# A change to a kernel

A Trainium2 kernel in raw Bass. Each change is traced through the code before it is run; then its result is given, and at the end why.

## The inputs

The reference program's inputs, by name, type and shape:

~~~text
x: float32 [6250, 128]
src: int32 [206250]
dst: int32 [206250]
edge_attr_128: float32 [206250, 128]
L0_gnn_W_w: float32 [128, 128]
L0_gnn_W_b: float32 [128]
L0_gnn_a_w: float32 [256, 1]
L0_gnn_a_b: float32 [1]
L1_gnn_ln_gamma: float32 [128]
L1_gnn_ln_beta: float32 [128]
L1_gnn_phi_w1: float32 [128, 128]
L1_gnn_phi_b1: float32 [128]
L1_gnn_phi_w2: float32 [128, 128]
L1_gnn_phi_b2: float32 [128]
L1_gnn_theta_w: float32 [128, 128]
L1_gnn_theta_b: float32 [128]
L2_gnn_Wl: float32 [128, 128]
L2_gnn_bl: float32 [128]
L2_gnn_Wr: float32 [128, 128]
L2_gnn_br: float32 [128]
L3_gnn_W: float32 [128, 128]
L3_gnn_att_src: float32 [1, 4, 32]
L3_gnn_att_dst: float32 [1, 4, 32]
L3_gnn_bias: float32 [128]
~~~

## The kernel

This version passes the check below. Parts that the changes do not touch are left out, as marked.

~~~python
import concourse.bass as bass
from concourse import mybir
from contextlib import ExitStack
F32 = mybir.dt.float32
I32 = mybir.dt.int32
BF16 = mybir.dt.bfloat16
ALU = mybir.AluOpType
ACT = mybir.ActivationFunctionType
AX = mybir.AxisListType
ENG = mybir.EngineType
P = 128
N, E, D = 6250, 206250, 128
HEADS, HEAD_DIM = 4, 32
NB = -(-N // P)
# ... lines 15 to 17 left out
HALF = 16
PAIRS = HALF // 2
ET = 1616
E_LAST = E - (P - 1) * ET
NPAIR = -(-((E + NB * (2 * P - 1)) // (2 * P)) // (2 * PAIRS)) * 2 * PAIRS
NT = 2 * NPAIR
NH = NT // HALF
NTX = NT + 4 * HALF
SLOTS = NT * P
PAYC = NTX
W = 132
# ... lines 29 to 34 left out
BLOCK_RANGE = "block numbers are clamped to 0..NB-1 where they are made"
# ... lines 36 to 39 left out
class PhaseSemaphores:
    def __init__(self, nc):
        self.nc, self.taken = nc, []
    def __call__(self):
        self.taken.append(self.nc.alloc_semaphore(fresh("sem")))
# ... lines 45 to 49 left out
    def __init__(self, eng, sem, start=0):
        self.eng, self.sem, self.n, self.start = eng, sem, 0, start
    def link(self, ins):
        self.n += 1
        ins.then_inc(self.sem, 1)
        self.eng.wait_ge(self.sem, self.start + self.n)
# ... lines 56 to 59 left out
def gnn_kernel(nc, ins, out):
    es = ExitStack()
    sb = lambda shape, dt=F32: es.enter_context(nc.sbuf_tensor(fresh("buf"), shape, dt))
# ... lines 63 to 68 left out
    with es:
# ... lines 70 to 73 left out
        idx = sb([P, NTX], I32)
# ... lines 75 to 79 left out
        agg = sb([P, NB, W])
# ... lines 81 to 83 left out
        with nc.sbuf_tensor([P, NB, 1], F32) as a_src:
# ... lines 85 to 95 left out
        with nc.sbuf_tensor([P, NB, 2 * HEADS], F32) as seg:
# ... lines 97 to 100 left out
def sort_phase(nc, ins, x_sb, iota, ident, ones, pay_a, pay_b, blk_a, blk_b, listed):
    es = ExitStack()
    sb = lambda shape, dt=F32: es.enter_context(nc.sbuf_tensor(fresh("buf"), shape, dt))
    sem = PhaseSemaphores(nc)
    es.callback(sem.give_back)
    G = HALF // 2
    with es:
        src, dst, eno = sb([P, ET], I32), sb([P, ET], I32), sb([P, ET], I32)
        after = sb([P, ET], I32)
# ... lines 110 to 122 left out
        ps = es.enter_context(nc.psum_tensor(fresh("psum"), [P, 3, 512], F32))
        loaded, made, filled, dve_chain, pool_chain, counted, prefixed, ranked = (sem() for _ in range(8))
        staged, slot_free, out0, out1 = (sem() for _ in range(4))
        rank_a, rank_b, scattering, consts = sem(), sem(), sem(), sem()
        recorded, in_dram, ran, counted_falls, fell, run_known = (sem() for _ in range(6))
        assert PAYC % 4 == 0 and ET % (2 * G) == 0
        with nc.Block() as block:
            @block.sync
            def _(sp):
# ... lines 132 to 151 left out
                with sp.If(1 - scattered):
                    with sp.Fori(0, NPAIR // PAIRS) as i:
                        starts = nc.values_load_multi_w_load_instructions(
                            qfrom[0:1, bass.ds(i * PAIRS, PAIRS)], engines=[ENG.SP], min_val=0, max_val=E,
                            skip_runtime_bounds_check_because="the starts are clamped to 0..E where they are made")[1]
# ... lines 157 to 192 left out
            def _(act):
                n = ET // (2 * G)
                def stage(k):
# ... lines 196 to 319 left out
def load_order(nc, pay, idx, eid, loc):
    with (nc.sbuf_tensor([P, NTX, 4], I32) as rec, nc.semaphore() as loaded, nc.semaphore() as spread, nc.Block() as block):
# ... lines 322 to 335 left out
def load_order_by_dst(nc, pay, ones, blk, idx, loc, first):
    es = ExitStack()
    sb = lambda shape, dt=F32: es.enter_context(nc.sbuf_tensor(fresh("buf"), shape, dt))
    sem = lambda: es.enter_context(nc.semaphore(fresh("sem")))
    HP = NPAIR // 2
    assert HP <= 512
    with es:
        rec, blkf, pair_blk, place, valid, node = sb([P, NTX, 4], I32), sb([1, NPAIR]), sb([P, NPAIR]), sb([P, NT]), sb([P, NT]), sb([P, NT])
        ps = es.enter_context(nc.psum_tensor(fresh("psum"), [P, 2, 512], F32))
        loaded, floated, spread, dve_chain = (sem() for _ in range(4))
        with nc.Block() as block:
# ... lines 347 to 350 left out
            def _(pe):
                pe.wait_ge(floated, 1)
                for k in range(2):
                    last = nc.tensor.matmul(ps[:, k, 0:HP], ones[0:1, :], blkf[:, k * HP:(k + 1) * HP], start=True, stop=True)
# ... lines 355 to 402 left out
    return dict(stage=sb([P, KB, j, P]), hT=sb([P, j, P]), psT=es.enter_context(nc.psum_tensor(fresh("psum"), [P, j, 512], F32)),
                psO=es.enter_context(nc.psum_tensor(fresh("psum"), [P, 512], F32)), staged=sem(), transposed=sem(), turned=sem(),
                produced=sem(), consumed=sem(), j=j)
# ... lines 406 to 416 left out
                t = nc.tensor.transpose(m["psT"][:, j, 0:P], m["stage"][:, k, j, :], ident[:])
# ... lines 418 to 431 left out
def l0_nodes(nc, c, ins, a_src):
    es = ExitStack()
    sb = lambda shape, dt=F32: es.enter_context(nc.sbuf_tensor(fresh("buf"), shape, dt))
    sem = lambda: es.enter_context(nc.semaphore(fresh("sem")))
    tab = c["tab"]
    with es:
        tmp, st, m = sb([P, NB, D]), ln_buffers(sb, sem), mm_buffers(es, nc, sb, sem, 1)
        w, wb, aw = sb([D, D]), sb([P, D]), sb([P, 2, D])
        loaded, stats, dve_chain, tabled, stored, scored = (sem() for _ in range(6))
# ... lines 441 to 479 left out
def onehot(nc, c, oh, tile0):
    return nc.vector.tensor_tensor(oh, bc(c["iota"][:].unsqueeze(1), [P, HALF, P]),
                                   bc(c["loc"][:, bass.ds(tile0, HALF)].unsqueeze(2), [P, HALF, P]), ALU.is_equal)
# ... lines 483 to 485 left out
def pair_blocks(nc, engine, blk, i, h, ahead=0):
    return nc.values_load_multi_w_load_instructions(
        blk[0:1, bass.ds(i * (2 * PAIRS) + (h + ahead) * PAIRS, PAIRS)], engines=[engine], min_val=0, max_val=NB - 1,
        skip_runtime_bounds_check_because=BLOCK_RANGE)[1]
def sum_pairs(nc, ps, oh, rows, width):
    for q in range(PAIRS):
        for s in range(2):
            last = nc.tensor.matmul(ps[:, q // 3, (q % 3) * W:(q % 3) * W + width], oh[:, 2 * q + s, :], rows[:, 2 * q + s, 0:width],
# ... lines 494 to 500 left out
def turn_onehot(nc, c, oh, psT, sg):
    for t in range(4):
        last = nc.tensor.transpose(psT[:, sg % 2, t * P:(t + 1) * P], oh[:, 4 * sg + t, :], c["ident"][:])
    return last
def l0_edges(nc, c, ins, blk, a_src):
    es = ExitStack()
    sb = lambda shape, dt=F32: es.enter_context(nc.sbuf_tensor(fresh("buf"), shape, dt))
    sem = PhaseSemaphores(nc)
    es.callback(sem.give_back)
    agg = c["agg"]
    with es:
        stage, rows, oh = sb([P, 2, HALF], I32), sb([P, 2, HALF, W]), sb([P, 2, HALF, P])
# ... lines 513 to 515 left out
        psT = es.enter_context(nc.psum_tensor(fresh("psum"), [P, 2, 512], F32))
        psE = es.enter_context(nc.psum_tensor(fresh("psum"), [P, 512], F32))
        psM = es.enter_context(nc.psum_tensor(fresh("psum"), [P, 2, 512], F32))
        psA = es.enter_context(nc.psum_tensor(fresh("psum"), [P, 3, 512], F32))
        (loaded, staged, got0, got1, gathering, hot, ohT_ps, ohT_ready, expanded, maxed, max_turned, max_run, max_spread, newmax,
         weights, weighted, summed, scaled, added, dve_chain) = (sem() for _ in range(20))
        got = (got0, got1)
        DV = 6
        with nc.Block() as block:
# ... lines 525 to 539 left out
            def _(act):
# ... lines 541 to 546 left out
                def weigh(n, h):
                    act.wait_ge(newmax, n + 1)
                    nc.scalar.activation(p[:, h, :], e2[:], ACT.Exp, bias=negm[:])
                    nc.scalar.activation(fac[:, h:h + 1], mold[:], ACT.Exp, bias=negm[:]).then_inc(weights, 1)
# ... lines 551 to 564 left out
            def _(pe):
                def spread(n, h, blocks):
                    pe.wait_ge(hot, n + 1)
                    for sg in range(4):
                        if sg >= 2:
                            pe.wait_ge(ohT_ready, 4 * n + (sg - 1))
                        turn_onehot(nc, c, hot16[:, h], psT, sg).then_inc(ohT_ps, 1)
                        if sg >= 1:
                            expand(n, sg - 1, blocks)
                    expand(n, 3, blocks)
# ... lines 575 to 579 left out
                def expand(n, sg, blocks):
                    pe.wait_ge(ohT_ready, 4 * n + (sg + 1))
                    for t in range(4):
                        last = nc.tensor.matmul(psE[:, 4 * sg + t:4 * sg + t + 1], ohT[:, sg % 2, t * P:(t + 1) * P],
                                                flat(a_src[:, bass.ds(blocks[(4 * sg + t) // 2], 1), :]), start=True, stop=True)
                    last.then_inc(expanded, 1)
                b0 = nc.values_load_multi_w_load_instructions(blk[0:1, 0:PAIRS], engines=[ENG.PE], min_val=0, max_val=NB - 1,
                                                              skip_runtime_bounds_check_because=BLOCK_RANGE)[1]
                spread(0, 0, b0)
                maximum(0)
                with pe.Fori(0, NH // 2) as i:
                    for h in range(2):
                        blocks = pair_blocks(nc, ENG.PE, blk, i, h, 1)
# ... lines 593 to 599 left out
            def _(dve):
# ... lines 601 to 610 left out
                def weigh(n, h):
                    lp = Chain(dve, dve_chain, start=n * DV + 5)
                    dve.wait_ge(max_turned, n + 1)
                    lp.link(nc.vector.tensor_reduce(m1[:], psM[0:1, 0, 0:P], AX.X, ALU.max))
                    nc.vector.tensor_tensor(mrun[:], mrun[:], m1[:], ALU.max).then_inc(max_run, 1)
                    dve.wait_ge(max_spread, n + 1)
                    lp.link(nc.vector.tensor_scalar(mold[:], negm[:], -1.0, None, ALU.mult))
                    nc.vector.tensor_scalar(negm[:], psM[:, 1, 0:1], -1.0, None, ALU.mult).then_inc(newmax, 1)
                    dve.wait_ge(weights, n + 1)
                    nc.vector.tensor_tensor(oh[:, h], hot16[:, h], bc(p[:, h, :].unsqueeze(2), [P, HALF, P]), ALU.mult).then_inc(weighted, 1)
                    assert lp.n == DV - 4
# ... lines 622 to 630 left out
                with dve.Fori(0, NH // 2) as i:
                    for h in range(2):
                        scores(2 * i + (h + 1), 1 - h, 256 * i + 256 + 256 * h)
                        onehot(nc, c, hot16[:, h], half_of(i, h, 2)).then_inc(hot, 1)
                        blocks = pair_blocks(nc, ENG.DVE, blk, i, h)
# ... lines 636 to 639 left out
def l0_finish(nc, c):
    agg, x = c["agg"], c["x"]
    es = ExitStack()
    sb = lambda shape, dt=F32: es.enter_context(nc.sbuf_tensor(fresh("buf"), shape, dt))
    sem = lambda: es.enter_context(nc.semaphore(fresh("sem")))
    with es:
        z, zi = sb([P, 1]), sb([P, 1])
        ps = es.enter_context(nc.psum_tensor(fresh("psum"), [P, 512], F32))
        dve_chain, zed, total = sem(), sem(), sem()
# ... lines 649 to 660 left out
def store_phase(nc, x_sb, out):
    with nc.semaphore() as stored, nc.Block() as block:
# ... lines 663 to 671 left out
def l1_nodes(nc, c, ins, table1):
    es = ExitStack()
    sb = lambda shape, dt=F32: es.enter_context(nc.sbuf_tensor(fresh("buf"), shape, dt))
    sem = lambda: es.enter_context(nc.semaphore(fresh("sem")))
# ... lines 676 to 703 left out
def l1_edges(nc, c, ins, blk, table1):
    es = ExitStack()
    sb = lambda shape, dt=F32: es.enter_context(nc.sbuf_tensor(fresh("buf"), shape, dt))
    sem = PhaseSemaphores(nc)
    es.callback(sem.give_back)
    agg, tab, edges = c["agg"], c["tab"], ins["edge_attr_128"]
    G = 4 * P
    with es:
        stage, xn, ea, oh = sb([P, 2, 2, HALF], I32), sb([P, 2, HALF, D]), sb([P, 2, HALF, D]), sb([P, 2, HALF, P])
# ... lines 713 to 715 left out
        psX = es.enter_context(nc.psum_tensor(fresh("psum"), [P, 2, 512], F32))
        psS = es.enter_context(nc.psum_tensor(fresh("psum"), [P, 2, 512], F32))
        psA = es.enter_context(nc.psum_tensor(fresh("psum"), [P, 2, 512], F32))
        (loaded, staged, got0, got1, gathering, hot, ohT_ps, ohT_ready, expanded, partial, s_ready, s_act, sT_ps, sT_ready, h_ps,
         h_ready, theta_ps, biased, msg_ready, summed, added) = (sem() for _ in range(21))
        got = (got0, got1)
        with nc.Block() as block:
# ... lines 723 to 730 left out
            def _(pool):
                with pool.Fori(0, NH // 2) as i:
                    for h in range(2):
                        pool.wait_ge(staged, 2 * i + (h + 1))
                        pool.sem_inc(gathering, 1)
# ... lines 736 to 738 left out
            def _(act):
                act.wait_ge(loaded, 64)
                for h in range(2):
                    nc.scalar.copy(stage[:, h, 0], c["idx"][:, h * HALF:(h + 1) * HALF])
                    nc.scalar.copy(stage[:, h, 1], c["eid"][:, h * HALF:(h + 1) * HALF]).then_inc(staged, 1)
                with act.Fori(0, NH // 2) as i:
                    for h in range(2):
                        n4 = 8 * i + 4 * h
                        for g in range(4):
                            act.wait_ge(ohT_ps, 8 * i + (4 * h + g + 1))
                            if g >= 2:
                                act.wait_ge(expanded, 8 * i + (4 * h + g - 1))
                            nc.scalar.copy(ohT[:, g % 2], psH[:, g % 2]).then_inc(ohT_ready, 1)
# ... lines 752 to 754 left out
                        for g in range(4):
                            act.wait_ge(sT_ps, 8 * i + (4 * h + g + 1))
                            nc.scalar.copy(sT[:, g], psS[:, g % 2]).then_inc(sT_ready, 1)
# ... lines 758 to 764 left out
                        nc.scalar.copy(stage[:, h, 1], c["eid"][:, bass.ds(half_of(i, h, 2), HALF)]).then_inc(staged, 1)
            @block.tensor
            def _(pe):
                pe.wait_ge(loaded, 64)
                with pe.Fori(0, NH // 2) as i:
                    for h in range(2):
                        at = lambda g: 8 * i + (4 * h + g + 1)
                        blocks = pair_blocks(nc, ENG.PE, blk, i, h)
                        def expand(g):
                            pe.wait_ge(ohT_ready, at(g))
                            if g >= 2:
                                pe.wait_ge(s_ready, at(g - 2))
                            for t in range(4):
                                last = nc.tensor.matmul(psX[:, g % 2, t * P:(t + 1) * P], ohT[:, g % 2, t * P:(t + 1) * P],
                                                        flat(tab[:, bass.ds(blocks[(4 * g + t) // 2], 1), 0:D]), start=True, stop=True)
                            last.then_inc(expanded, 1)
# ... lines 781 to 783 left out
                        def theta(g):
                            pe.wait_ge(h_ready, at(g))
                            for t in range(4):
                                last = nc.tensor.matmul(psX[:, g % 2, t * P:(t + 1) * P], hS[:, g % 2, t * P:(t + 1) * P], w2[:],
                                                        start=True, stop=True)
                            last.then_inc(theta_ps, 1)
                        def total(g):
                            pe.wait_ge(msg_ready, at(g))
                            if g >= 2:
                                pe.wait_ge(added, i * (2 * PAIRS) + (h * PAIRS + 2 * (g - 1) + 1))
                            for q in range(2):
                                for k in range(2):
                                    last = nc.tensor.matmul(psA[:, g % 2, q * P:(q + 1) * P], oh[:, h, 4 * g + 2 * q + k, :],
                                                            msg[:, g % 2, (2 * q + k) * P:(2 * q + k + 1) * P], start=(k == 0), stop=(k == 1))
                            last.then_inc(summed, 1)
                        pe.wait_ge(hot, 2 * i + (h + 1))
                        for g in range(4):
                            if g >= 2:
                                pe.wait_ge(ohT_ready, at(g - 2))
                            turn_onehot(nc, c, oh[:, h], psH, g).then_inc(ohT_ps, 1)
# ... lines 804 to 806 left out
                        for g in range(4):
# ... lines 808 to 810 left out
                            for t in range(4):
                                last = nc.tensor.transpose(psS[:, g % 2, t * P:(t + 1) * P], s[:, g % 2, t * P:(t + 1) * P], c["ident"][:])
                            last.then_inc(sT_ps, 1)
# ... lines 814 to 818 left out
                        pe.wait_ge(added, i * (2 * PAIRS) + (h * PAIRS + 1))
# ... lines 820 to 827 left out
            def _(dve):
                nc.vector.memset(agg[:], 0.0).then_inc(added, 1)
                dve.wait_ge(loaded, 64)
                onehot(nc, c, oh[:, 0], 0).then_inc(hot, 1)
                with dve.Fori(0, NH // 2) as i:
                    for h in range(2):
                        at = lambda g: 8 * i + (4 * h + g + 1)
                        blocks = pair_blocks(nc, ENG.DVE, blk, i, h)
# ... lines 836 to 843 left out
                        def add(g):
                            dve.wait_ge(summed, at(g))
                            for q in range(2):
                                dve.wait_ge(added, i * (2 * PAIRS) + (h * PAIRS + 2 * g + q + 1))
                                a = flat(agg[:, bass.ds(blocks[2 * g + q], 1), 0:D])
                                nc.vector.tensor_tensor(a, a, psA[:, g % 2, q * P:(q + 1) * P], ALU.add).then_inc(added, 1)
                        dve.wait_ge(got[h], 512 * i + 512)
                        for g in range(4):
# ... lines 852 to 855 left out
                            dve.wait_ge(expanded, at(g))
                            nc.vector.tensor_tensor(s[:, g % 2], s[:, g % 2], psX[:, g % 2], ALU.add).then_inc(s_ready, 1)
                        onehot(nc, c, oh[:, 1 - h], half_of(i, h, 1)).then_inc(hot, 1)
# ... lines 859 to 866 left out
def l1_finish(nc, c, ins):
    es = ExitStack()
    sb = lambda shape, dt=F32: es.enter_context(nc.sbuf_tensor(fresh("buf"), shape, dt))
    sem = lambda: es.enter_context(nc.semaphore(fresh("sem")))
    tab, agg, x = c["tab"], c["agg"], c["x"]
    with es:
# ... lines 873 to 875 left out
        with nc.Block() as block:
# ... lines 877 to 882 left out
            def _(act):
                act.wait_ge(ready, 1)
                mm_scalar(act, m, lambda k, bl, stage: nc.scalar.activation(stage[:, 0, :], flat(tab[:, bass.ds(bl, 1), 0:D]), ACT.Silu))
# ... lines 886 to 890 left out
            def _(dve):
                ch = Chain(dve, dve_chain)
                ch.link(nc.vector.tensor_tensor(tab[:, :, 0:D], tab[:, :, 0:D], agg[:, :, 0:D], ALU.add))
                dve.wait_ge(loaded, 32)
                ch.link(nc.vector.tensor_tensor(x[:], x[:], bc(b[:].unsqueeze(1), [P, NB, D]), ALU.add))
                dve.sem_inc(ready, 1)
# ... lines 897 to 901 left out
def l2_nodes(nc, c):
    es = ExitStack()
    sb = lambda shape, dt=F32: es.enter_context(nc.sbuf_tensor(fresh("buf"), shape, dt))
    sem = lambda: es.enter_context(nc.semaphore(fresh("sem")))
    tab = c["tab"]
    f = tab[:, :, 0:D]
    with es:
        tmp, st = sb([P, NB, D]), ln_buffers(sb, sem)
        dve_chain, tabled, stored = (sem() for _ in range(3))
        with nc.Block() as block:
# ... lines 912 to 920 left out
            def _(dve):
                ch = Chain(dve, dve_chain)
                ln_stats(ch, None, c["x"][:], tmp, st)
                ch.link(nc.vector.memset(tab[:, :, D:W], 1.0))
                norm_nodes(ch, nc, st, c["x"][:], f)
                ch.link(nc.vector.tensor_scalar(f, f, 0.0, None, ALU.max))
                dve.sem_inc(tabled, 1)
def l2_edges(nc, c, blk):
    es = ExitStack()
    sb = lambda shape, dt=F32: es.enter_context(nc.sbuf_tensor(fresh("buf"), shape, dt))
    sem = lambda: es.enter_context(nc.semaphore(fresh("sem")))
    agg = c["agg"]
    with es:
        stage, rows, oh = sb([P, 2, HALF], I32), sb([P, 2, HALF, W]), sb([P, 2, HALF, P])
        psA = es.enter_context(nc.psum_tensor(fresh("psum"), [P, 2, 3, 512], F32))
        staged, got0, got1, gathering, hot, summed, added = (sem() for _ in range(7))
        got = (got0, got1)
        with nc.Block() as block:
            @block.gpsimd
            def _(pool):
                with pool.Fori(0, NH // 2) as i:
                    for h in range(2):
                        pool.wait_ge(staged, 2 * i + (h + 1))
                        pool.sem_inc(gathering, 1)
                        gather_half(nc, pool, c["table"], stage[:, h], rows[:, h], got[h], W)
            @block.scalar
            def _(act):
                for h in range(2):
                    nc.scalar.copy(stage[:, h], c["idx"][:, h * HALF:(h + 1) * HALF]).then_inc(staged, 1)
                with act.Fori(0, NH // 2) as i:
                    for h in range(2):
                        act.wait_ge(summed, 2 * i + (h + 1))
                        nc.scalar.copy(stage[:, h], c["idx"][:, bass.ds(half_of(i, h, 2), HALF)]).then_inc(staged, 1)
            @block.tensor
            def _(pe):
                with pe.Fori(0, NH // 2) as i:
                    for h in range(2):
                        pe.wait_ge(hot, 2 * i + (h + 1))
                        pe.wait_ge(got[h], 256 * i + 256)
                        sum_pairs(nc, psA[:, h], oh[:, h], rows[:, h], D + 1).then_inc(summed, 1)
            @block.vector
            def _(dve):
                nc.vector.memset(agg[:], 0.0).then_inc(added, 1)
                onehot(nc, c, oh[:, 0], 0).then_inc(hot, 1)
                with dve.Fori(0, NH // 2) as i:
                    for h in range(2):
                        dve.wait_ge(added, i * (2 * PAIRS) + (h * PAIRS + 1))
                        onehot(nc, c, oh[:, 1 - h], half_of(i, h, 1)).then_inc(hot, 1)
                        blocks = pair_blocks(nc, ENG.DVE, blk, i, h)
                        dve.wait_ge(summed, 2 * i + (h + 1))
                        add_pairs(nc, dve, agg, psA[:, h], blocks, D + 1, added, i, h)
def l2_finish(nc, c, ins):
    es = ExitStack()
    sb = lambda shape, dt=F32: es.enter_context(nc.sbuf_tensor(fresh("buf"), shape, dt))
    sem = lambda: es.enter_context(nc.semaphore(fresh("sem")))
    tab, agg, x = c["tab"], c["agg"], c["x"]
    o, mean = tab[:, :, 0:D], agg[:, :, 0:D]
    sh = [P, NB, D]
    with es:
# ... lines 980 to 983 left out
        with nc.Block() as block:
# ... lines 985 to 991 left out
            def _(act):
                act.wait_ge(ready, 1)
                def fill(k, b, stage):
                    nc.scalar.copy(stage[:, 0, :], flat(tab[:, bass.ds(b, 1), 0:D]))
                    return nc.scalar.copy(stage[:, 1, :], flat(agg[:, bass.ds(b, 1), 0:D]))
# ... lines 997 to 1004 left out
            def _(dve):
                ch = Chain(dve, dve_chain)
                ch.link(nc.vector.tensor_scalar(deg[:].unsqueeze(2), agg[:, :, D:D + 1], 1.0, None, ALU.max))
# ... lines 1008 to 1011 left out
                dve.sem_inc(ready, 1)
# ... lines 1013 to 1026 left out
assert HEADS * HW == W
def heads(ap):
    return ap.rearrange("p t (h k) -> p t h k", h=HEADS)
def features(rows):
    return heads(rows)[:, :, :, 0:HEAD_DIM]
def scores_of(rows):
    return heads(rows)[:, :, :, HEAD_DIM:HW].rearrange("p t h o -> p t (h o)")
def l3_nodes(nc, c, ins, seg):
    es = ExitStack()
    sb = lambda shape, dt=F32: es.enter_context(nc.sbuf_tensor(fresh("buf"), shape, dt))
    sem = lambda: es.enter_context(nc.semaphore(fresh("sem")))
    tab = c["tab"]
    with es:
        tmp, st, m = sb([P, NB, D]), ln_buffers(sb, sem), mm_buffers(es, nc, sb, sem, 1)
        w, wT, att, low = sb([D, D]), sb([D, D]), sb([P, 2, D]), sb([1, W])
        psW = es.enter_context(nc.psum_tensor(fresh("psum"), [P, 512], F32))
        loaded, stats, dve_chain, tabled, stored, w_turned, w_ready = (sem() for _ in range(7))
        with nc.Block() as block:
# ... lines 1045 to 1055 left out
            def _(act):
                ln_sqrt(nc, act, st, 1)
                act.wait_ge(stats, 1)
                mm_scalar(act, m, lambda k, b, stage: nc.scalar.activation(
                    stage[:, 0, :], flat(c["x"][:, bass.ds(b, 1), :]), ACT.Relu,
# ... lines 1061 to 1068 left out
            def _(dve):
                ch = Chain(dve, dve_chain)
                ch.link(nc.vector.memset(low[:], 0.0))
                ch.link(nc.vector.memset(low[:].rearrange("o (h k) -> o h k", h=HEADS)[:, :, HEAD_DIM:HW], NEG))
                dve.wait_ge(w_turned, 1)
                nc.vector.tensor_copy(wT[:], psW[:, 0:D]).then_inc(w_ready, 1)
                ln_stats(ch, None, c["x"][:], tmp, st)
                dve.sem_inc(stats, 1)
                dve.wait_ge(loaded, 48)
                mm_vector(nc, dve, m, lambda b, ps, i, k: nc.vector.tensor_copy(
                    tab[:, bass.ds(b, 1), :].rearrange("p b (h k) -> p (b h) k", h=HEADS)[:, :, 0:HEAD_DIM],
                    ps.rearrange("p (h k) -> p h k", h=HEADS)).then_inc(m["consumed"], 1))
                dve.wait_ge(m["consumed"], NB)
                for k, score in enumerate((scores_of(tab[:]), seg[:, :, 0:HEADS])):
                    ch.link(nc.vector.tensor_tensor(heads(tmp[:]), features(tab[:]), bc(heads(att[:, k:k + 1]), [P, NB, HEADS, HEAD_DIM]), ALU.mult))
                    ch.link(nc.vector.tensor_reduce(score, heads(tmp[:]), AX.X, ALU.add))
                dve.sem_inc(tabled, 1)
                mx = seg[:, :, HEADS:]
                ch.link(nc.vector.tensor_tensor(mx, scores_of(tab[:]), seg[:, :, 0:HEADS], ALU.add))
                ch.link(nc.vector.scalar_tensor_tensor(mx, mx, SLOPE, mx, ALU.mult, ALU.max))
                ch.link(nc.vector.tensor_copy(c["agg"][:], tab[:]))
                ch.link(nc.vector.memset(scores_of(c["agg"][:]), 1.0))
def l3_edges(nc, c, blk, seg, first):
# ... lines 1092 to 1101 stand in the diff
        packed, packedT = sb([P, 2, P]), sb([P, 2, P], BF16)
# ... lines 1103 to 1117 stand in the diff
        tile_of = lambda i, h: i * (R * HALF) + h * HALF
        def blocks_of(engine, i, h):
            return nc.values_load_multi_w_load_instructions(
                blk[0:1, bass.ds(first_of(i, h), PAIRS)], engines=[engine], min_val=0, max_val=NB - 1,
                skip_runtime_bounds_check_because=BLOCK_RANGE)[1]
        with nc.Block() as block:
            @block.gpsimd
            def _(pool):
                def gather(m, s):
                    pool.wait_ge(staged, m + 1)
# ... lines 1128 to 1137 stand in the diff
                    act.wait_ge(ohT_ps, 4 * m + (g + 1))
# ... lines 1139 to 1145 stand in the diff
                def have(m, blocks):
                    act.wait_ge(maxed, 8 * m + 1)
# ... lines 1148 to 1183 stand in the diff
                    if g:
                        pe.wait_ge(ohT_ready, 4 * m + g)
                    for t in range(4):
                        last = nc.tensor.transpose(psT[:, t * P:(t + 1) * P], oh[:, s, 4 * g + t, :], c["ident"][:])
                    last.then_inc(ohT_ps, 1)
                def begin(m, s):
                    pe.wait_ge(packs, m + 1)
                    pe.wait_ge(hot, m + 1)
                    nc.tensor.transpose(psK[:, 0:P], packed[:, 0], c["ident"][:])
                    nc.tensor.transpose(psK[:, P:2 * P], packed[:, 1], c["ident"][:]).then_inc(pack_ps, 1)
                    turn(m, s, 0)
                def score(m, g, beginning=False):
                    pe.wait_ge(ohT_ready, 4 * m + (g + 1))
                    for q in (2 * g, 2 * g + 1):
                        if q >= 2 or not beginning:
                            pe.wait_ge(reduced, 8 * m + (q - 1))
                        for k in range(2):
                            t = 2 * q + k
                            o = psQ[:, q % 2, k, :]
                            e = ohT16[:, g % 2, (t % 4) * P:(t % 4 + 1) * P]
                            nc.tensor.matmul(o.rearrange("p (k e) -> p k e", k=HEADS), bar[:], bc(e.unsqueeze(1), [P, HEADS, P]),
                                             start=True, stop=False)
                            for j in range(HEADS):
                                last = nc.tensor.matmul(o[:, j * P:(j + 1) * P], pick[:, (t % 8) * HEADS + j, :], packedT[:, t // 8, :],
                                                        start=False, stop=(j == HEADS - 1))
                        last.then_inc(scored, 1)
# ... lines 1210 to 1223 stand in the diff
                for g in range(4):
                    if g < 3:
                        turn(0, 0, g + 1)
                    score(0, g, beginning=True)
                with pe.Fori(0, NH // R) as i:
                    for h in range(R):
                        n, m, s = R * i + h, R * i + (h + 1), (h + 1) % R
# ... lines 1231 to 1248 stand in the diff
                    dve.wait_ge(got[s], rows_at)
                    lp = Chain(dve, splitting, start=m * 5)
                    sc = scores_of(rows[:, s]).rearrange("p (g t) k -> p g t k", g=2)
                    as_t = lambda b: b.rearrange("p g (t k) -> p g t k", k=HEADS)
                    lp.link(nc.vector.tensor_copy(as_t(part[:]), sc))
                    nc.vector.tensor_copy(packed[:, :, 0:K], part[:])
                    lp.link(nc.vector.tensor_tensor(as_t(rest[:]), sc, as_t(part[:]), ALU.subtract))
                    lp.link(nc.vector.tensor_copy(part[:], rest[:]))
                    nc.vector.tensor_copy(packed[:, :, K:2 * K], part[:])
                    lp.link(nc.vector.tensor_tensor(rest[:], rest[:], part[:], ALU.subtract))
                    lp.link(nc.vector.tensor_copy(part[:], rest[:]))
                    nc.vector.tensor_copy(packed[:, :, 2 * K:3 * K], part[:]).then_inc(packs, 1)
                def reduce(m, q):
                    dve.wait_ge(scored, 8 * m + (q + 1))
                    nc.vector.tensor_reduce(best[:, q], psQ[:, q % 2].rearrange("p s (k e) -> p k s e", k=HEADS),
                                            AX.XY, ALU.max).then_inc(reduced, 1)
                def raise_max(m, blocks):
                    lp = Chain(dve, raising, start=m * 2)
                    dve.wait_ge(had, m + 1)
                    dve.wait_ge(reduced, 8 * m + 8)
                    lp.link(nc.vector.tensor_tensor(best[:], best[:], now[:, :, 0:HEADS], ALU.add))
                    lp.link(nc.vector.scalar_tensor_tensor(best[:], best[:], SLOPE, best[:], ALU.mult, ALU.max))
                    for q in range(PAIRS):
                        dve.wait_ge(maxed, 8 * m + (q + 1))
                        a = flat(seg[:, bass.ds(blocks[q], 1), HEADS:])
                        nc.vector.tensor_tensor(a, a, best[:, q], ALU.max).then_inc(maxed, 1)
                def drop(m, first_pair):
                    dve.wait_ge(renewed, m + 1)
                    lp = Chain(dve, dropping, start=m)
                    lp.link(nc.vector.tensor_tensor(fall[:], now[:, :, HEADS:], new[:], ALU.subtract))
                    nc.vector.tensor_tensor(fall[:], fall[:], bc(first[:, bass.ds(first_pair, PAIRS)].unsqueeze(2), [P, PAIRS, HEADS]),
                                            ALU.mult).then_inc(fell, 1)
                def score(n, h):
                    dve.wait_ge(expanded, n + 1)
                    lp = Chain(dve, weighing, start=n * 2)
                    lp.link(nc.vector.tensor_tensor(z[:], psE[:, :, 0:HEADS], scores_of(rows[:, h]), ALU.add))
                    lp.link(nc.vector.scalar_tensor_tensor(z[:], z[:], SLOPE, z[:], ALU.mult, ALU.max))
                    nc.vector.tensor_tensor(z[:], z[:], psE[:, :, HEADS:], ALU.subtract).then_inc(zed, 1)
                def weigh(n, h):
                    dve.wait_ge(weights, n + 1)
                    f = features(rows[:, h])
                    nc.vector.tensor_tensor(f, f, bc(heads(rows[:, h])[:, :, :, HEAD_DIM:HW], [P, HALF, HEADS, HEAD_DIM]), ALU.mult).then_inc(weighted, 1)
                def add(n, pairs, blocks):
                    for q in pairs:
                        a = agg[:, bass.ds(blocks[q], 1), :].rearrange("p b (h k) -> p (b h) k", h=HEADS)
                        dve.wait_ge(added, 16 * n + (2 * q + 1))
                        nc.vector.tensor_tensor(a, a, bc(factor[:, q, :].unsqueeze(2), [P, HEADS, HW]), ALU.mult).then_inc(added, 1)
                        dve.wait_ge(added, 16 * n + (2 * q + 2))
                        nc.vector.tensor_tensor(a, a, sums(q).rearrange("p (h k) -> p h k", h=HEADS), ALU.add).then_inc(added, 1)
                nc.vector.memset(packed[:], 0.0).then_inc(cleared, 1)
                dve.wait_ge(cleared, 1)
                ch = Chain(dve, cleared, start=1)
                ch.link(nc.vector.tensor_tensor(picks[:], c["ident"][:, 0:K], c["ident"][:, K:2 * K], ALU.add))
                ch.link(nc.vector.tensor_tensor(picks[:], picks[:], c["ident"][:, 2 * K:3 * K], ALU.add))
                ch.link(nc.vector.tensor_copy(pick[:], bc(picks[:].unsqueeze(2), [P, K, P])))
# ... lines 1304 to 1341 stand in the diff
          nc.semaphore("l3_loaded") as loaded, nc.semaphore("l3_chain") as dve_chain, nc.Block() as block):
        @block.sync
        def _(sp):
            sp.dma_start(bias[:], row_of(ins["L3_gnn_bias"]).broadcast_to([P, D])).then_inc(loaded, 16)
        @block.vector
        def _(dve):
            ch = Chain(dve, dve_chain)
            ch.link(nc.vector.reciprocal(inv[:], scores_of(agg[:])))
            sums = features(agg[:])
            ch.link(nc.vector.tensor_tensor(sums, sums, bc(inv[:].unsqueeze(3), [P, NB, HEADS, HEAD_DIM]), ALU.mult))
            ch.link(nc.vector.tensor_tensor(heads(x[:]), heads(x[:]), sums, ALU.add))
            dve.wait_ge(loaded, 16)
            ch.link(nc.vector.tensor_tensor(x[:], x[:], bc(bias[:].unsqueeze(1), [P, NB, D]), ALU.add))
_INS = ["x", "src", "dst", "edge_attr_128", "L0_gnn_W_w", "L0_gnn_W_b", "L0_gnn_a_w", "L0_gnn_a_b", "L1_gnn_ln_gamma",
        "L1_gnn_ln_beta", "L1_gnn_phi_w1", "L1_gnn_phi_b1", "L1_gnn_phi_w2", "L1_gnn_phi_b2", "L1_gnn_theta_w",
        "L1_gnn_theta_b", "L2_gnn_Wl", "L2_gnn_bl", "L2_gnn_Wr", "L2_gnn_br", "L3_gnn_W", "L3_gnn_att_src",
        "L3_gnn_att_dst", "L3_gnn_bias"]
def kernel(**inputs):
    import numpy as np
    import concourse.bacc as bacc
    from concourse.bass_utils import run_bass_kernel_spmd as run
# ... lines 1363 to 1372 left out
~~~

## The check

Each version is built for the chip and then run in the instruction-level simulator with its race detector on. The run must end, and the outputs must be finite and agree with the reference within bounds. A version can fail by a data race, a semaphore race, a deadlock, NaN or inf, wrong values, a read of memory that it has not written, or a refusal by the build. The simulator fills memory that was never written with NaN and refuses most reads of bytes that still belong to an earlier tile.

## Change 1, to the kernel above

~~~diff
--- before.py
+++ after.py
@@ -1092,10 +1092,10 @@
     es = ExitStack()
     sb = lambda shape, dt=F32: es.enter_context(nc.sbuf_tensor(fresh("buf"), shape, dt))
     sem = lambda: es.enter_context(nc.semaphore(fresh("sem")))
-    agg, S, R = c["agg"], 2 * HEADS, 3
+    agg, S, R = c["agg"], 2 * HEADS, 4
     K = HALF // 2 * HEADS
     turned = flat(c["tab"][:])
-    assert NH % R == 0 and R * HALF * P <= NB * W
+    assert NH % R == 0 and 2 * HALF * P <= NB * W
     with es:
         stage, rows, oh = sb([P, R, HALF], I32), sb([P, R, HALF, W]), sb([P, R, HALF, P])
         ohT16 = sb([P, 2, 4 * P], BF16)
@@ -1103,15 +1103,16 @@
         pick, bar, picks = sb([P, K, P], BF16), sb([P, P], BF16), sb([P, K])
         part, rest = sb([P, 2, K], BF16), sb([P, 2, K])
         best, now, new = sb([P, PAIRS, HEADS]), sb([P, PAIRS, S]), sb([P, PAIRS, HEADS])
+        before = sb([1, NH // R * PAIRS], I32)
         fall, factor, z = sb([P, PAIRS, HEADS]), sb([P, PAIRS, HEADS]), sb([P, HALF, HEADS])
         psT = es.enter_context(nc.psum_tensor(fresh("psum"), [P, 512], F32))
         psK = es.enter_context(nc.psum_tensor(fresh("psum"), [P, 512], F32))
         psQ = es.enter_context(nc.psum_tensor(fresh("psum"), [P, 2, 2, 512], F32))
         psA = es.enter_context(nc.psum_tensor(fresh("psum"), [P, 2, 512], F32))
         psE = psK[:, 2 * P:2 * P + HALF * S].rearrange("p (t k) -> p t k", k=S)
-        (staged, got0, got1, got2, gathering, hot, packs, pack_ps, pack_ready, ohT_ps, ohT_ready, scored, reduced, maxed, cleared, consts,
-         splitting, raising, weighing, had, renewed, dropping, fell, factored, expanded, zed, weights, weighted, summed, added) = (sem() for _ in range(30))
-        got = (got0, got1, got2)
+        (staged, got0, got1, got2, got3, gathering, hot, packs, pack_ps, pack_ready, ohT_ps, ohT_ready, scored, reduced, maxed, cleared, consts,
+         splitting, raising, weighing, had, renewed, dropping, fell, expanded, zed, weights, weighted, summed_six, summed_two, added) = (sem() for _ in range(31))
+        got = (got0, got1, got2, got3)
         sums = lambda q: psA[:, q // 3 % 2, (q % 3) * W:(q % 3 + 1) * W]
         halves_got = lambda i, h: 256 * i + 256 * (h // R + 1)
         first_of = lambda i, h: i * (R * PAIRS) + h * PAIRS
@@ -1128,10 +1129,9 @@
                     pool.sem_inc(gathering, 1)
                     gather_half(nc, pool, c["table"], stage[:, s], rows[:, s], got[s], W)
                 gather(0, 0)
-                gather(1, 1)
                 with pool.Fori(0, NH // R) as i:
                     for h in range(R):
-                        gather(R * i + (h + 2), (h + 2) % R)
+                        gather(R * i + (h + 1), (h + 1) % R)
             @block.scalar
             def _(act):
                 def turn(m, s, g):
@@ -1139,7 +1139,7 @@
                     if g >= 2:
                         act.wait_ge(scored, 8 * m + 2 * (g - 1))
                     nc.scalar.copy(ohT16[:, g % 2], psT[:])
-                    nc.scalar.copy(turned[:, (s * 4 + g) * 4 * P:(s * 4 + g + 1) * 4 * P], psT[:]).then_inc(ohT_ready, 1)
+                    nc.scalar.copy(turned[:, (s % 2 * 4 + g) * 4 * P:(s % 2 * 4 + g + 1) * 4 * P], psT[:]).then_inc(ohT_ready, 1)
                 def pack(m):
                     act.wait_ge(pack_ps, m + 1)
                     nc.scalar.copy(flat(packedT[:]), psK[:, 0:2 * P]).then_inc(pack_ready, 1)
@@ -1148,36 +1148,36 @@
                     for q in range(PAIRS):
                         last = nc.scalar.copy(now[:, q, :], flat(seg[:, bass.ds(blocks[q], 1), :]))
                     last.then_inc(had, 1)
-                def renew(m, blocks):
-                    act.wait_ge(maxed, 8 * m + 9)
+                def renew(n, blocks):
+                    act.wait_ge(maxed, 8 * n + 9)
                     for q in range(PAIRS):
                         last = nc.scalar.copy(new[:, q, :], flat(seg[:, bass.ds(blocks[q], 1), HEADS:]))
                     last.then_inc(renewed, 1)
-                    act.wait_ge(fell, m + 1)
-                    nc.scalar.activation(factor[:], fall[:], ACT.Exp).then_inc(factored, 1)
-                for s in range(R):
+                for s in range(R - 1):
                     nc.scalar.copy(stage[:, s], c["idx"][:, s * HALF:(s + 1) * HALF]).then_inc(staged, 1)
                 b0 = blocks_of(ENG.Activation, 0, 0)
                 pack(0)
                 for g in range(4):
                     turn(0, 0, g)
                 have(0, b0)
-                renew(0, b0)
                 with act.Fori(0, NH // R) as i:
+                    blocks = blocks_of(ENG.Activation, i, 0)
                     for h in range(R):
                         n, m, s = R * i + h, R * i + (h + 1), (h + 1) % R
                         pack(m)
                         turn(m, s, 0)
                         turn(m, s, 1)
+                        renew(n, blocks)
+                        turn(m, s, 2)
+                        turn(m, s, 3)
                         act.wait_ge(zed, n + 1)
                         nc.scalar.activation(scores_of(rows[:, h]), z[:], ACT.Exp).then_inc(weights, 1)
-                        turn(m, s, 2)
-                        turn(m, s, 3)
+                        act.wait_ge(fell, n + 1)
+                        nc.scalar.activation(factor[:], fall[:], ACT.Exp)
                         blocks = blocks_of(ENG.Activation, i, h + 1)
                         have(m, blocks)
-                        act.wait_ge(summed, 2 * n + 2)
-                        nc.scalar.copy(stage[:, h], c["idx"][:, bass.ds(tile_of(i, h + R), HALF)]).then_inc(staged, 1)
-                        renew(m, blocks)
+                        act.wait_ge(summed_two, n + 1)
+                        nc.scalar.copy(stage[:, (h + 3) % R], c["idx"][:, bass.ds(tile_of(i, h + 3), HALF)]).then_inc(staged, 1)
             @block.tensor
             def _(pe):
                 def turn(m, s, g):
@@ -1210,14 +1210,15 @@
                 def spread(n, h, blocks):
                     pe.wait_ge(maxed, 8 * n + 9)
                     for t in range(HALF):
-                        last = nc.tensor.matmul(psE[:, t, :], turned[:, (h * HALF + t) * P:(h * HALF + t + 1) * P],
+                        last = nc.tensor.matmul(psE[:, t, :], turned[:, (h % 2 * HALF + t) * P:(h % 2 * HALF + t + 1) * P],
                                                 flat(seg[:, bass.ds(blocks[t // 2], 1), :]), start=True, stop=True)
                     last.then_inc(expanded, 1)
-                def total(h, pairs):
+                def total(h, pairs, summed):
                     for q in pairs:
                         for k in range(2):
                             last = nc.tensor.matmul(sums(q), oh[:, h, 2 * q + k, :], rows[:, h, 2 * q + k, :], start=(k == 0), stop=(k == 1))
                     last.then_inc(summed, 1)
+                pe.sem_inc(summed_six, 1)
                 pe.wait_ge(consts, 1)
                 begin(0, 0)
                 pe.wait_ge(pack_ready, 1)
@@ -1231,18 +1232,20 @@
                         blocks = blocks_of(ENG.PE, i, h)
                         begin(m, s)
                         pe.wait_ge(pack_ready, m + 1)
-                        spread(n, h, blocks)
                         for g in range(2):
                             turn(m, s, g + 1)
                             score(m, g)
+                        pe.wait_ge(added, 16 * n + 7)
+                        total((h + 3) % R, (6, 7), summed_two)
+                        spread(n, h, blocks)
                         turn(m, s, 3)
-                        pe.wait_ge(weighted, n + 1)
-                        pe.wait_ge(added, 16 * n + 1)
-                        total(h, range(6))
                         score(m, 2)
                         score(m, 3)
-                        pe.wait_ge(added, 16 * n + 7)
-                        total(h, (6, 7))
+                        pe.wait_ge(weighted, n + 1)
+                        pe.wait_ge(added, 16 * n + 17)
+                        total(h, range(6), summed_six)
+                pe.wait_ge(added, 16 * NH + 7)
+                total(R - 1, (6, 7), summed_two)
             @block.vector
             def _(dve):
                 def split(m, s, rows_at):
@@ -1304,38 +1307,52 @@
                 nc.vector.tensor_scalar(bar[:], c["ident"][:], -1.0, BIG, ALU.add, ALU.mult).then_inc(consts, 1)
                 dve.sem_inc(maxed, 1)
                 dve.sem_inc(added, 1)
+                nc.vector.memset(psA[:], 0.0)
+                nc.vector.memset(factor[:], 1.0)
+                nc.vector.memset(rows[:, R - 1, 12:], 0.0)
+                nc.vector.memset(oh[:, R - 1, 12:], 0.0)
+                ch.link(nc.vector.memset(before[:], 0))
+                ch.link(nc.vector.tensor_copy(before[:, PAIRS:].rearrange("o (i q) -> o i q", q=PAIRS),
+                                              blk[:, 0:NPAIR].rearrange("o (i r) -> o i r", r=R * PAIRS)[:, 0:NH // R - 1, (R - 1) * PAIRS:]))
                 onehot(nc, c, oh[:, 0], 0).then_inc(hot, 1)
                 onehot(nc, c, oh[:, 1], HALF).then_inc(hot, 1)
                 split(0, 0, 256)
                 for q in range(PAIRS):
                     reduce(0, q)
+                split(1, 1, 256)
                 raise_max(0, blocks_of(ENG.DVE, 0, 0))
-                split(1, 1, 256)
-                drop(0, 0)
                 with dve.Fori(0, NH // R) as i:
-                    blocks = blocks_of(ENG.DVE, i, 0)
+                    back = [nc.values_load_multi_w_load_instructions(
+                        before[0:1, bass.ds(i * PAIRS, PAIRS)], engines=[ENG.DVE], min_val=0, max_val=NB - 1,
+                        skip_runtime_bounds_check_because=BLOCK_RANGE)[1]]
                     for h in range(R):
                         n, m, s = R * i + h, R * i + (h + 1), (h + 1) % R
                         reduce(m, 0)
                         reduce(m, 1)
-                        score(n, h)
+                        dve.wait_ge(summed_six, n + 1)
+                        add(n, range(6), back[h])
                         reduce(m, 2)
                         reduce(m, 3)
-                        weigh(n, h)
-                        onehot(nc, c, oh[:, (h + 2) % R], tile_of(i, h + 2)).then_inc(hot, 1)
+                        dve.wait_ge(summed_two, n + 1)
+                        add(n, (6, 7), back[h])
+                        drop(n, first_of(i, h))
+                        score(n, h)
                         reduce(m, 4)
                         reduce(m, 5)
-                        dve.wait_ge(factored, n + 1)
-                        dve.wait_ge(summed, 2 * n + 1)
-                        add(n, range(6), blocks)
+                        weigh(n, h)
                         reduce(m, 6)
                         reduce(m, 7)
                         split(m + 1, (h + 2) % R, halves_got(i, h + 2))
-                        dve.wait_ge(summed, 2 * n + 2)
-                        add(n, (6, 7), blocks)
-                        blocks = blocks_of(ENG.DVE, i, h + 1)
-                        raise_max(m, blocks)
-                        drop(m, first_of(i, h + 1))
+                        onehot(nc, c, oh[:, (h + 2) % R], tile_of(i, h + 2)).then_inc(hot, 1)
+                        if h == 0:
+                            back.append(blocks_of(ENG.DVE, i, 0))
+                        back.append(blocks_of(ENG.DVE, i, h + 1))
+                        raise_max(m, back[-1])
+                dve.wait_ge(summed_six, NH + 1)
+                last = blocks_of(ENG.DVE, NH // R - 1, R - 1)
+                add(NH, range(6), last)
+                dve.wait_ge(summed_two, NH + 1)
+                add(NH, (6, 7), last)
 def l3_finish(nc, c, ins):
     agg, x = c["agg"], c["x"]
     with (nc.sbuf_tensor("l3_bias", [P, D], F32) as bias, nc.sbuf_tensor("l3_inverse", [P, NB, HEADS], F32) as inv,
~~~

### Trace

1. The diff, hunk by hunk.
   - Header: `R` goes 3→4; the assert now bounds `2 * HALF * P`. `stage`, `rows` and `oh` gain a fourth slot.
   - Buffers: `before` [1, NH//4·8] I32 is new. `got3`, `summed_six` and `summed_two` are added; `factored` and `summed` go.
   - Pool: `gather(1, 1)` goes; the loop gathers index `R * i + (h + 1)`.
   - ACT: `turned` is indexed by `s % 2`; `renew` moves to tile n; `factor` loses its semaphore; staging moves to slot `(h + 3) % R`.
   - PE: `spread` is indexed by `h % 2`; the totals run late, the last pairs one tile behind; a tail total is added.
   - DVE: initial memsets, `before`, adds for the previous tile, reordered splits, a tail add.

2. Constants. NB = 49. E + 49·255 = 218745, //256 = 854, rounded up to a multiple of 16 gives NPAIR = 864. NT = 1728, NH = 108, NTX = 1792. 108 % 4 = 0, so there are 27 trips. 2·16·128 = 4096 ≤ 6468. The assert holds.

3. Space. The fourth slots cost 8448 + 8192 + 64 bytes, and `before` costs 864, about 17.6 KB. The printed l3 buffers come to roughly 81 KB; the long-lived buffers that can be seen come to about 108 KB, below the roughly 208 KiB usable. Some declarations are left out, so no exact total is possible. PSUM is unchanged: psT 1, psK 1, psQ 4, psA 2, which is 8 banks.

4. Do the indices stay in range at the last trip (i = 26, h = 3)? `tile_of(i, h + 3)` = 1664 + 96 = 1760, ending at 1776 ≤ 1792. `first_of(i, h)` = 856, ending at 864. `blocks_of(i, h + 1)` starts at 864, the same as the old loop's last (35·24 + 24). `before[:, 8:]` has 208 elements and its source is 26·8 = 208. In range.

5. Is `factor` ordered now that `factored` is gone? ACT writes it after `fell` n+1, then runs `have(m, blocks)`, whose last copy increments `had`. `raise_max(m)` on DVE has `dve.wait_ge(had, m + 1)` before the next trip's `add`. The Trainium skill's PSUM page says ScalarE queues are strict FIFO, so `had` covers the exp. In the other direction, `fell` is raised after `add(n, ...)` on DVE. The first use reads the `memset(factor[:], 1.0)`. That closes.

6. psA, n = 0: `added` is 1 after its initial increment, and `summed_six` is 1 from `pe.sem_inc`. DVE adds six zeroed pairs and `added` reaches 13. PE's `wait_ge(added, 7)` means pairs 0 to 2 of bank 0 have been read, so pairs 6 and 7 may overwrite bank 0 while DVE reads bank 1. `total` of six waits for 16n + 17, which is all eight pairs added. Both directions are ordered. The first late total reads rows and oh slot 3, tiles 12 on, both zeroed; psA and `before` are zeroed too, so block 0 gains 0.

7. `turned` with two slots: ACT's turn for m = n+1 overwrites the half read by `spread(n - 1)`. ACT waited for `zed` n in the previous trip, and that follows `expanded` n. psE: `begin` of the next trip waits for `packs`, raised by the split that follows `score(n, h)` on DVE. Both are covered.

8. Does a middle trip progress? DVE: reduces 0 and 1, six adds, reduces 2 and 3, then `summed_two` n+1. From DVE's current trip PE has needed only `reduced` 8m+2 and `added` 16n+7 by then. ACT runs `renew(n)` after its turn 1 and needs `maxed` 8n+9, from the previous `raise_max`. `drop`, `spread`, `score(n)`, `zed`, `weights` and `weighted` then follow in turn; PE's `score(m, 3)` needs `reduced` 8m+5 and 8m+6, which reduces 4 and 5 give. No cycle here.

9. Slot reuse: ACT stages index n+3 into slot (n+3)%4 after `summed_two` n+1, when tile n−1, the slot's previous owner, is fully totalled. `staged` is then n+4, which is what `gather(n + 3)` waits for. Ordered.

10. Gather counts against the splits. Pool runs `gather(0, 0)` and then indices 1 to 108, h = 0..3 going to slots 1, 2, 3, 0. Slot 1 is filled only at h = 0, once per trip: 27 times. Each gather of a half raises its semaphore by 256, consistent with `split(0, 0, 256)`. The final value of `got1` is 27·256 = 6912.

11. The demands on `got1`: `split(1, 1, 256)` before the loop, met by trip 0. At h = 3, DVE runs `split(m + 1, (h + 2) % R, halves_got(i, h + 2))`: slot 5 % 4 = 1, value 256·i + 256·(5 // 4 + 1) = 256·(i + 2).
    - i = 0: 512, met by Pool's second trip (index 5).
    - i = 13: 3840, met by the gather of trip 14.
    - i = 26: 7168. That wants index 109, from a trip 27 that does not exist.

12. Does anything else close the gap? The old code's last split also wanted index 109: slot 1, 256·35 + 512 = 9472 = 37·256. It had the initial `gather(1, 1)` plus 36 loop gathers into slot 1, 37 in all. The removed prologue gather shifted the loop down by one, so its last index is 108. The split still looks two tiles ahead and is not guarded at the last trip. Pool's body ends with the loop; the next line is `@block.scalar`. `split` opens with `dve.wait_ge(got[s], rows_at)`.

13. Consequence: at n = 107 DVE stops at `got1` ≥ 7168 with 6912 reached. The last `onehot`, `raise_max(108)` and the tail adds never run. ACT stays in `have` or in its staging, or finishes, but DVE's block cannot end. The other slots: slot 0 at h = 2, i = 26 wants 7168 and has 1 + 27 = 28 gathers, met.

14. Weighing: the data orderings examined close, and no earlier certain fault appears. The missing gather stops DVE on every schedule in the last trip. The forecast is a hang on `got1`.

Verdict before the run: it deadlocks (chance of passing: 4 in 100).

### Result

The version deadlocked.

~~~text
DeadlockException: Deadlock detected!
simulate(): machine quiescent with 22 timeline(s) still parked — deadlock:
  The program has branches, so an instruction said to be still to come may never run.
  Core 0: DVE is stuck at I-8678 (TensorCopy, kernel.py:1256): sem_312 (Sem175) is 6912 and must be >= 7168. Everything found on this core that adds to it has run; PL I-5104 (DMACopy, kernel.py:485) is the last in program order.
  Core 0: PE is stuck at I-7328 (Matmult, kernel.py:1219): sem_340 (Sem203) is 1729 and must be >= 1735. DVE I-7550 (TensorTensor, kernel.py:1298) adds 1 on each pass of its loop, and DVE is stuck in that loop at I-8678; 79 more instructions would add to it.
  Core 0: PL is stuck at I-8941 (EventSemaphore): barrier_Pool_Activation_PE_DVE_SP_gather (Sem96) is 2 and must be >= 4. ACT I-8960 (Drain) would add 1, but comes 1 instruction after I-8933, where ACT is stuck; 9 more instructions would add to it.
  Core 0: SP is s
~~~

## Trying a fix

Steps 11 to 13 found this fault: DVE's TensorCopy in `split` is stuck with sem_312, `got1`, at 6912 of 7168. PE's 1729 of 1735 is the tail total's wait on `added`. A repair must supply slot 1's 28th gather, index 109; the two changed Pool lines withheld it.

~~~diff
--- before.py
+++ after.py
@@ -1130,7 +1130,8 @@
                     gather_half(nc, pool, c["table"], stage[:, s], rows[:, s], got[s], W)
                 gather(0, 0)
+                gather(1, 1)
                 with pool.Fori(0, NH // R) as i:
                     for h in range(R):
-                        gather(R * i + (h + 1), (h + 1) % R)
+                        gather(R * i + (h + 2), (h + 2) % R)
             @block.scalar
             def _(act):
~~~

Slots 0 and 1 now get 28 gathers each, slots 2 and 3 get 27, so every `halves_got` demand is met. Gather 109 needs `staged` 110, and ACT reaches 111. Gather n+2 still waits for its index, staged after tile n−2 is totalled, so reuse of `rows` stays ordered. No space is added. The remaining risk is the tail, which has not run: both totals should reach 109 there, but values are still unchecked. Chance of passing: 88 in 100.

The patched version passed the check.

The pass confirms that slot 1's 28th gather was the missing increment and that the tail totals and adds finish with values within bounds; the patched version was not run on a chip. The patch cures the fault. Supplying gather 109 was not the only possible repair, as the "must" above has it: no printed wait needs the `packs` count that the last `split` raises, so leaving that `split` out in the last trip would remove the demand instead (not tried). The patch gives up only the change's one-ahead Pool order and keeps the four slots, the late totals and the tail. `split` still looks two tiles ahead without a guard, but every wait on `got` is now met, so no other printed place needs mending.

## Why change 1 failed

The deciding rule comes from the code: a wait for at least a count is never met when the count lies above the sum of all increments. A chip would hang at the same wait (not run). Before the change, `gather(1, 1)` and the loop's `R * i + (h + 2)` ran Pool as far ahead as `split` looks, so the last unguarded split still found its gather.

The trace in hindsight. Steps 10 to 12 decided it and hold: they count slot 1's gathers, find the demand one gather above them, and name the removed prologue gather. Step 13 left open where ACT ends up; the message puts it at I-8933, one instruction before its drain, without printing there what it waits for. PE's stop in the tail agrees with step 6's counts. Step 3's total for the long-lived buffers rests partly on left-out lines; the program was built and simulated, so space did not decide. The pass of the patched version agrees with the orderings of steps 5 to 9 in the simulator only.

To carry over. When a change shortens a producer's prologue or lookahead, total its increments per slot over prologue and loop, and compare them with the largest value the consumer waits for in the last trip, where no later trip can make up the difference.
